# A change to a kernel

A Trainium2 kernel in Tile for eight cores. Each change is traced through the code before it is run; then its result is given, and at the end why.

## The inputs

From the reference program:

~~~python
kernel_name = 'mk_seq_preln_d1_jaxref_r4_5ad24f'
_drawn_inputs = setup_float32
def setup_float32(seed: int=0):
    np.random.seed(seed)
    _w = jnp.asarray
    def _L0_attn_setup():
        import jax, jax.numpy as jnp
        import numpy as np
        EMB = 256
        HEADS = 16
        key = jax.random.key(0)
        ks = jax.random.split(key, 6)
        s = 1.0 / np.sqrt(EMB)
        x = jax.random.normal(ks[0], (2, 512, EMB), dtype=jnp.float32)
        Wk = jax.random.normal(ks[1], (EMB, EMB), dtype=jnp.float32) * s
        Wq = jax.random.normal(ks[2], (EMB, EMB), dtype=jnp.float32) * s
        Wv = jax.random.normal(ks[3], (EMB, EMB), dtype=jnp.float32) * s
        Wo = jax.random.normal(ks[4], (EMB, EMB), dtype=jnp.float32) * s
        bo = jax.random.normal(ks[5], (EMB,), dtype=jnp.float32) * s
        return {'x': x, 'Wk': Wk, 'Wq': Wq, 'Wv': Wv, 'Wo': Wo, 'bo': bo}
    _L0_attn_in = _L0_attn_setup()
    def _L0_ffn_setup():
        import jax, jax.numpy as jnp
        import numpy as np
        B, T, D = (4, 512, 256)
        H, DH, E, SEL = (8, 64, 5, 2)
        def _topk_mask(logits, k):
            _, idx = jax.lax.top_k(logits, k)
            return jnp.sum(jax.nn.one_hot(idx, logits.shape[-1], dtype=logits.dtype), axis=-2)
        key = jax.random.key(0)
        ks = jax.random.split(key, 7)
        s = 0.02
        x = jax.random.normal(ks[0], (B, T, D), dtype=jnp.float32)
        Wq = jax.random.normal(ks[1], (D, H * DH), dtype=jnp.float32) * s
        Wk = jax.random.normal(ks[2], (D, H * DH), dtype=jnp.float32) * s
        Ws = jax.random.normal(ks[3], (D, H * E), dtype=jnp.float32) * s
        Wd = jax.random.normal(ks[4], (D, H * E), dtype=jnp.float32) * s
        Wv = jax.random.normal(ks[5], (E, D, DH), dtype=jnp.float32) * s
        Wo = jax.random.normal(ks[6], (E, DH, D), dtype=jnp.float32) * s
        return {'x': x, 'Wq': Wq, 'Wk': Wk, 'Ws': Ws, 'Wd': Wd, 'Wv': Wv, 'Wo': Wo}
    _L0_ffn_in = _L0_ffn_setup()
    _d = {'L0_attn_x': _L0_attn_in['x'], 'L0_attn_Wk': _L0_attn_in['Wk'], 'L0_attn_Wq': _L0_attn_in['Wq'], 'L0_attn_Wv': _L0_attn_in['Wv'], 'L0_attn_Wo': _L0_attn_in['Wo'], 'L0_attn_bo': _L0_attn_in['bo'], 'L0_ffn_Wq': _L0_ffn_in['Wq'], 'L0_ffn_Wk': _L0_ffn_in['Wk'], 'L0_ffn_Ws': _L0_ffn_in['Ws'], 'L0_ffn_Wd': _L0_ffn_in['Wd'], 'L0_ffn_Wv': _L0_ffn_in['Wv'], 'L0_ffn_Wo': _L0_ffn_in['Wo']}
    _x0 = _d['L0_attn_x']
    _d['L0_attn_x'] = jax.random.normal(jax.random.fold_in(jax.random.key(0), 1), (32, 512, 256), dtype=_x0.dtype)
    del _x0
    return _d
def setup_float32(seed=0):
    import zlib
    import numpy as np
    out = dict(_drawn_inputs(seed))
    spreads = {}
    factors = {'L0_attn_Wk': 2.908,
     'L0_attn_Wq': 2.859,
     'L0_ffn_Wq': 8.0,
     'L0_ffn_Wk': 8.0,
     'L0_ffn_Ws': 6.204,
     'L0_ffn_Wd': 5.668,
     'L0_ffn_Wv': 2.857,
     'L0_ffn_Wo': 2.765}
    for name, (base, spread) in spreads.items():
        noise = np.random.default_rng([zlib.crc32(name.encode()), seed]).standard_normal(out[name].shape)
        drawn = base * np.exp(spread * noise) if base else spread * noise
        out[name] = jnp.asarray(drawn.astype(out[name].dtype))
    for name, factor in factors.items():
        out[name] = (out[name] * factor).astype(out[name].dtype)
    return out
def setup_inputs():
    return {k: jnp.asarray(v).astype(jnp.bfloat16) for k, v in setup_float32(0).items()}
~~~

## The kernel

This version passes the check below.

~~~python
import concourse.tile as tile
import concourse.bass as bass
from concourse import mybir
from concourse.masks import make_identity
dt = mybir.dt
A = mybir.AluOpType
F = mybir.ActivationFunctionType
AX = mybir.AxisListType
BF = dt.bfloat16
FP = dt.float32
HF = dt.float16
NB = 4
def input_shard_spec():
    return {"L0_attn_x": (("core_a", "core_b", "hbm"), None, None)}
def kernel(tc, ins, outs):
    nc = tc.nc
    x = ins["L0_attn_x"]
    out = outs[0]
    eps_ln = 1e-5
    from contextlib import ExitStack
    with ExitStack() as es:
        cst = es.enter_context(tc.sbuf_pool(name="cst", bufs=1))
        b2 = es.enter_context(tc.sbuf_pool(name="b2", bufs=2))
        b3 = es.enter_context(tc.sbuf_pool(name="b3", bufs=3))
        x4 = es.enter_context(tc.sbuf_pool(name="x4", bufs=3))
        pp = es.enter_context(tc.sbuf_pool(name="pp", bufs=6))
        psS = es.enter_context(tc.psum_pool(name="psS", bufs=3))
        psM = es.enter_context(tc.psum_pool(name="psM", bufs=2))
        xt = [cst.tile([128, 4, 256], BF, name=f"x{b}") for b in range(NB)]
        for b in range(1):
            nc.sync.dma_start(out=xt[b][:], in_=x[b].rearrange("(p t) d -> p t d", t=4))
        ident = cst.tile([128, 128], BF, name="ident")
        make_identity(nc, ident[:])
        identh = cst.tile([128, 128], HF, name="identh")
        wnat = {}
        natall = b3.tile([128, 2624], HF, name="PR")[:, 0:2048].bitcast(BF).rearrange("p (w c i) -> p w c i", w=4, c=2)
        for i, n in enumerate(["Wk", "Wq", "Wv", "Wo"]):
            wnat[n] = natall[:, i]
            eng = nc.scalar if i % 2 == 0 else nc.sync
            eng.dma_start(out=wnat[n], in_=ins["L0_attn_" + n][:].rearrange("(c p) i -> p c i", p=128))
        for b in range(1, NB):
            nc.sync.dma_start(out=xt[b][:], in_=x[b].rearrange("(p t) d -> p t d", t=4))
        bo = cst.tile([128, 256], BF, name="bo")
        nc.sync.dma_start(out=bo[:], in_=ins["L0_attn_bo"][:].unsqueeze(0).broadcast_to([128, 256]))
        wq2 = cst.tile([128, 2, 512], BF, name="wq2")
        nc.sync.dma_start(out=wq2[:], in_=ins["L0_ffn_Wq"][:].rearrange("(c p) n -> p c n", p=128))
        wk2 = cst.tile([128, 2, 512], BF, name="wk2")
        nc.sync.dma_start(out=wk2[:], in_=ins["L0_ffn_Wk"][:].rearrange("(c p) n -> p c n", p=128))
        wvg = cst.tile([128, 2, 400], BF, name="wvg")
        for c in range(2):
            nc.sync.dma_start(out=wvg[:, c, 0:320].rearrange("p (e k) -> p e k", e=5),
                              in_=ins["L0_ffn_Wv"][:, 128 * c:128 * c + 128, :].rearrange("e p k -> p e k"))
        nc.sync.dma_start(out=wvg[:, :, 320:360], in_=ins["L0_ffn_Ws"][:].rearrange("(c p) n -> p c n", p=128))
        nc.sync.dma_start(out=wvg[:, :, 360:400], in_=ins["L0_ffn_Wd"][:].rearrange("(c p) n -> p c n", p=128))
        wo2 = cst.tile([128, 3, 256], BF, name="wo2")
        nc.gpsimd.memset(wo2[:, 2, :], 0.0)
        wo2f = ins["L0_ffn_Wo"][:].rearrange("e k d -> (e k) d")
        nc.sync.dma_start(out=wo2[:, 0:2, :], in_=wo2f[0:256, :].rearrange("(c p) d -> p c d", p=128))
        nc.sync.dma_start(out=wo2[0:64, 2, :], in_=wo2f[256:320, :])
        mhalf = cst.tile([128, 4], FP, name="mhalf")
        nc.gpsimd.memset(mhalf[:], -0.5)
        V1 = [cst.tile([128, 4, 336], HF, name=f"V1_{i}") for i in range(2)]
        V2 = [cst.tile([128, 4, 8, 66], HF, name=f"V2_{i}") for i in range(3)]
        for i in range(2):
            nc.gpsimd.memset(V1[i][:, :, 0:288].rearrange("p t (h d) -> p t h d", d=18)[:, :, :, 16:18], 1.0)
            nc.gpsimd.memset(V1[i][:, :, 288:336], 1.0)
        for i in range(3):
            nc.gpsimd.memset(V2[i][:, :, :, 64:66], 1.0)
        R1 = cst.tile([128, NB, 64], FP, name="R1")
        R2 = cst.tile([128, NB, 32], FP, name="R2")
        wT = {}
        pmask = cst.tile([128, 2], FP, name="pmask")
        st = [dict() for _ in range(NB)]
        from contextlib import nullcontext
        hp = nullcontext
        queue = {"D": [], "P": []}
        order = [0]
        def later(eng, chain, cost, fn, deadline=1000, ready=0):
            order[0] += 1
            queue[eng].append((deadline, order[0], chain, ready, cost, fn))
            queue[eng].sort(key=lambda q: q[:2])
        def pop(eng, now):
            seen = set()
            for q in queue[eng]:
                if q[2] not in seen and q[3] <= now:
                    queue[eng].remove(q)
                    q[5]()
                    return q[4]
                seen.add(q[2])
            return 0
        def pending(chain):
            return any(q[2] == chain for e in "DP" for q in queue[e])
        def flush(chain):
            while pending(chain):
                for e in "DP":
                    for q in [q for q in queue[e] if q[2] == chain]:
                        queue[e].remove(q)
                        q[5]()
        def ln_stats(src, n):
            bs = b3.tile([128, n, 6], FP, name=f"bs{n}")
            mv = b3.tile([128, n, 2], FP, name=f"mv{n}")
            for t in range(n):
                nc.vector.bn_stats(bs[:, t, :], src[t])
            for t in range(n):
                nc.vector.bn_aggr(mv[:, t, :], bs[:, t, :])
            ve = b3.tile([128, n], FP, name=f"ve{n}")
            nc.vector.tensor_scalar(ve[:], mv[:, :, 1], eps_ln, None, A.add)
            rs = b3.tile([128, n], FP, name=f"rs{n}")
            nc.gpsimd.tensor_tensor(rs[:], ve[:], mhalf[:, 0:n], A.pow)
            credit["P"] -= 0.25 * n
            return mv, rs
        def ln_apply(src, n, mv, rs, eng):
            xn = b2.tile([128, n, 256], HF, name=f"xn{n}")
            for t in range(n):
                eng.tensor_scalar(xn[:, t, :], src[t], mv[:, t, 0:1], rs[:, t:t + 1], A.subtract, A.mult)
            if eng is nc.gpsimd:
                credit["P"] -= 0.53 * n
            return xn
        credit = {"E": 0.0, "D": 0.0, "P": 0.0}
        def transpose_all(src, n, name):
            tp = psM.tile([128, 2, 128 * n], HF, name="m")
            for k in range(2):
                for t in range(n):
                    nc.tensor.transpose(tp[:, k, 128 * t:128 * t + 128], src[t][:, 128 * k:128 * k + 128], identh[:])
            d = b2.tile([128, 2, 128 * n], HF, name=name)
            with hp():
                nc.vector.tensor_copy(d[:], tp[:])
            return d
        def prep_first():
            def evac(eng, dst, src):
                if eng is nc.scalar:
                    nc.scalar.activation(dst, src, F.Copy)
                else:
                    eng.tensor_copy(dst, src)
            def wtrans(n, eng):
                tp = psM.tile([128, 2, 256], BF, name="m")
                for c in range(2):
                    for k in range(2):
                        nc.tensor.transpose(tp[:, k, 128 * c:128 * c + 128], wnat[n][:, c, 128 * k:128 * k + 128], ident[:])
                t = cst.tile([128, 2, 256], BF, name=f"wT{n}")
                evac(eng, t[:], tp[:])
                wT[n] = t
            src = [xt[0][:, t, :] for t in range(4)]
            bs = b3.tile([128, 4, 6], FP, name="bs4")
            mv = b3.tile([128, 4, 2], FP, name="mv4")
            for t in range(4):
                nc.vector.bn_stats(bs[:, t, :], src[t])
            for t in range(4):
                nc.vector.bn_aggr(mv[:, t, :], bs[:, t, :])
            ve = b3.tile([128, 4], FP, name="ve4")
            nc.vector.tensor_scalar(ve[:], mv[:, :, 1], eps_ln, None, A.add)
            rs = b3.tile([128, 4], FP, name="rs4")
            nc.gpsimd.tensor_tensor(rs[:], ve[:], mhalf[:], A.pow)
            wtrans("Wk", nc.scalar)
            wtrans("Wq", nc.scalar)
            nc.vector.tensor_copy(identh[:], ident[:])
            for par in range(2):
                nc.vector.tensor_reduce(pmask[:, par:par + 1], ident[:].rearrange("p (s two d) -> p s two d", two=2, d=16)[:, :, par, :], AX.XY, A.add)
            wtrans("Wv", nc.scalar)
            wtrans("Wo", nc.scalar)
            nm = b3.tile([128, 4], FP, name="nm4")
            nc.vector.scalar_tensor_tensor(nm[:], mv[:, :, 0], -1.0, rs[:], A.mult, A.mult)
            xn = b2.tile([128, 4, 256], HF, name="xn4")
            for t in range(4):
                nc.vector.tensor_scalar(xn[:, t, :], src[t], rs[:, t:t + 1], nm[:, t:t + 1], A.mult, A.add)
            tp = [psS.tile([128, 512], HF, name="S") for _ in range(2)]
            for t in range(4):
                for k in range(2):
                    nc.tensor.transpose(tp[k][:, 128 * t:128 * t + 128], xn[:, t, 128 * k:128 * k + 128], identh[:])
            xT = b2.tile([128, 2, 512], HF, name="xT1")
            evac(nc.vector, xT[:, 0, :], tp[0][:])
            evac(nc.scalar, xT[:, 1, :], tp[1][:])
            qT = b2.tile([128, 2, 512], HF, name="q1T")
            kT = b2.tile([128, 2, 2, 512], HF, name="k1T")
            for c in range(2):
                kd = b2.tile([128, 512], HF, name="kd")
                for w, dst, eng in (("Wk", kd[:], nc.vector), ("Wq", qT[:, c, :], nc.scalar)):
                    ps = psM.tile([128, 512], FP, name="m")
                    for k in range(2):
                        nc.tensor.matmul(ps[:], wT[w][:, k, 128 * c:128 * c + 128], xT[:, k, :], start=(k == 0), stop=(k == 1))
                    evac(eng, dst, ps[:])
                for par in range(2):
                    nc.vector.tensor_scalar(kT[:, c, par, :], kd[:], pmask[:, par:par + 1], None, A.mult)
            st[0].update(q1=qT, k1=kT)
            return xT
        def prep_first_v(xT):
            for tp in range(2):
                ps = psM.tile([128, 2, 256], FP, name="m")
                for j in range(2):
                    t = 2 * tp + j
                    for k in range(2):
                        nc.tensor.matmul(ps[:, j, :], xT[:, k, 128 * t:128 * t + 128], wT["Wv"][:, k, :], start=(k == 0), stop=(k == 1))
                with hp():
                    nc.vector.tensor_copy(V1[0][:, 2 * tp:2 * tp + 2, 0:288].rearrange("p t (h d) -> p t h d", d=18)[:, :, :, 0:16], ps[:].rearrange("p t (h d) -> p t h d", d=16))
                yield 0.55, 0.6, 0
        def proj(w, xT, j, dst):
            ps = psM.tile([128, 512], FP, name="m")
            for k in range(2):
                nc.tensor.matmul(ps[:], w[:, k, 128 * j:128 * j + 128], xT[:, k, :], start=(k == 0), stop=(k == 1))
            with hp():
                nc.vector.tensor_copy(dst, ps[:])
        def prep1(b):
            src = [xt[b][:, t, :] for t in range(4)]
            mv, rs = ln_stats(src, 4)
            xn = ln_apply(src, 4, mv, rs, nc.gpsimd)
            yield 0, 1.8, 5
            xT = transpose_all([xn[:, t, :] for t in range(4)], 4, "xT1")
            yield 0.6, 0.65, 1
            qT = b2.tile([128, 2, 512], HF, name="q1T")
            kT = b2.tile([128, 2, 2, 512], HF, name="k1T")
            for c in range(2):
                kd = b2.tile([128, 512], HF, name="kd")
                proj(wT["Wk"], xT, c, kd[:])
                for par in range(2):
                    later("D", ("k", b), 0.27, lambda c=c, par=par, kd=kd: nc.vector.tensor_scalar(kT[:, c, par, :], kd[:], pmask[:, par:par + 1], None, A.mult), need[("p", b)])
                yield 0.55, 0.6, 0
                proj(wT["Wq"], xT, c, qT[:, c, :])
                yield 0.55, 0.6, 0
                ps = psM.tile([128, 2, 256], FP, name="m")
                for j in range(2):
                    t = 2 * c + j
                    for k in range(2):
                        nc.tensor.matmul(ps[:, j, :], xT[:, k, 128 * t:128 * t + 128], wT["Wv"][:, k, :], start=(k == 0), stop=(k == 1))
                with hp():
                    nc.vector.tensor_copy(V1[b % 2][:, 2 * c:2 * c + 2, 0:288].rearrange("p t (h d) -> p t h d", d=18)[:, :, :, 0:16], ps[:].rearrange("p t (h d) -> p t h d", d=16))
                yield 0.55, 0.6, 0
            st[b].update(q1=qT, k1=kT)
        def resid(b):
            st[b]["x2"] = x4.tile([128, 4, 256], FP, name="x2")
            for hf in range(2):
                later("P", ("r", b), 1.1, lambda hf=hf: nc.gpsimd.tensor_tensor(st[b]["x2"][:, 2 * hf:2 * hf + 2, :], xt[b][:, 2 * hf:2 * hf + 2, :], bo[:].unsqueeze(1).broadcast_to([128, 2, 256]), A.add), 0)
        def mid(b, hf):
            O1 = st[b]["O1"]
            ts = (2 * hf, 2 * hf + 1)
            if hf == 0:
                resid(b)
                st[b]["mo"] = b3.tile([128, 4, 40, 2], HF, name="mo")
            x2, mo = st[b]["x2"], st[b]["mo"]
            credit["P"] -= pop("P", now[0]) if hf == 0 else 0
            oT = transpose_all([O1[:, t, :] for t in ts], 2, "oT")
            yield 0.3, 0.35, 1
            flush(("r", b))
            ps = psM.tile([128, 2, 256], FP, name="m")
            for j in range(2):
                for k in range(2):
                    nc.tensor.matmul(ps[:, j, :], oT[:, k, 128 * j:128 * j + 128], wT["Wo"][:, k, :], start=(k == 0), stop=(k == 1))
            with hp():
                nc.vector.tensor_tensor(x2[:, ts[0]:ts[1] + 1, :], ps[:], x2[:, ts[0]:ts[1] + 1, :], A.add)
            yield 0.8, 0.6, 0
            src = [x2[:, t, :] for t in ts]
            mv, rs = ln_stats(src, 2)
            yield 0, 1.0, 2
            xn = ln_apply(src, 2, mv, rs, nc.vector)
            yield 0, 0.6, 1
            xT = transpose_all([xn[:, j, :] for j in range(2)], 2, "xT2")
            yield 0.3, 0.35, 1
            xv = b2.tile([128, 2, 320], HF, name="xv")
            gl = b2.tile([128, 2, 16, 5], FP, name="gl")
            for j in range(2):
                ps = psM.tile([128, 400], FP, name="m")
                for k in range(2):
                    nc.tensor.matmul(ps[:], xT[:, k, 128 * j:128 * j + 128], wvg[:, k, :], start=(k == 0), stop=(k == 1))
                with hp():
                    nc.vector.tensor_copy(gl[:, j, :, :], ps[:, 320:400].rearrange("p (g e) -> p g e", e=5))
                    nc.vector.tensor_scalar(xv[:, j, :], ps[:, 0:320], 0.5, None, A.mult)
                yield 0.45, 0.55, 0
            yield 0, 0, 1
            glf = gl[:].rearrange("p t g e -> p (t g) e")
            th = b2.tile([128, 2, 40], FP, name="th")
            nc.scalar.activation(th[:], gl[:, :, 0:8, :], F.Tanh, scale=0.5)
            m1 = b2.tile([128, 32], FP, name="m1")
            eq = b2.tile([128, 32, 5], FP, name="eq")
            m1b = m1[:].unsqueeze(2).broadcast_to([128, 32, 5])
            msk = b2.tile([128, 2, 80], HF, name="msk")
            wv = b2.tile([128, 2, 40, 2], HF, name="wv")
            ch, dl = ("v", b, hf), need[("m", b, hf)]
            def top_a():
                nc.vector.tensor_reduce(m1[:], glf, AX.X, A.max)
                nc.vector.tensor_tensor(eq[:], glf, m1b, A.is_equal)
            def top_b():
                nc.vector.scalar_tensor_tensor(eq[:], eq[:], -1e30, glf, A.mult, A.add)
                nc.vector.tensor_reduce(m1[:], eq[:], AX.X, A.max)
            def top_c():
                nc.vector.tensor_tensor(msk[:].rearrange("p t (g e) -> p (t g) e", e=5), glf, m1b, A.is_ge)
                for j in range(2):
                    nc.vector.scalar_tensor_tensor(wv[:, j, :, :], th[:, j, :].unsqueeze(2).broadcast_to([128, 40, 2]), 1.0,
                                                   msk[:, j, 0:40].unsqueeze(2).broadcast_to([128, 40, 2]), A.add, A.mult)
            later("D", ch, 0.5, top_a, dl)
            later("D", ch, 0.5, top_b, dl)
            later("D", ch, 0.55, top_c, dl)
            if hf == 0:
                st[b]["qk2"] = b3.tile([128, 4, 2, 512], HF, name="qk2")
            qk2 = st[b]["qk2"]
            def vtile(j):
                t = {}
                def alloc():
                    t["pr"] = b3.tile([128, 2624], HF, name="PR")[:, 0:2560].rearrange("p (h e k) -> p h e k", h=8, e=5)
                def adds():
                    pr = t["pr"]
                    e, sp = ("D", 0.45) if (b, hf) == (3, 1) else ("P", 1.1)
                    eng = nc.vector if e == "D" else nc.gpsimd
                    s1 = b2.tile([128, 8, 2, 64], HF, name="s1")
                    s2 = b2.tile([128, 8, 64], HF, name="s2")
                    for hh in range(2):
                        later(e, ch, sp, lambda hh=hh: eng.tensor_tensor(s1[:, 4 * hh:4 * hh + 4], pr[:, 4 * hh:4 * hh + 4, 0:2, :], pr[:, 4 * hh:4 * hh + 4, 2:4, :], A.add), dl)
                    later(e, ch, sp, lambda: eng.tensor_tensor(s2[:], s1[:, :, 0, :], s1[:, :, 1, :], A.add), dl)
                    later(e, ch, sp, lambda: eng.tensor_tensor(V2[b % 3][:, ts[j], :, 0:64], s2[:], pr[:, :, 4, :], A.add), dl)
                moe_prod(lambda: t["pr"], lambda: xv[:, j, :].rearrange("p (e k) -> p e k", e=5).unsqueeze(1).broadcast_to([128, 8, 5, 64]), lambda: wv[:, j, :, :],
                         ch, dl, alloc, adds)
            vtile(0)
            vtile(1)
            later("D", ch, 0.16, lambda: nc.vector.tensor_copy(mo[:, ts[0]:ts[1] + 1], msk[:, :, 40:80].unsqueeze(3).broadcast_to([128, 2, 40, 2])), dl)
            for p in range(4):
                ps = psM.tile([128, 2, 256], FP, name="m")
                for i, w in enumerate((wq2, wk2)):
                    for k in range(2):
                        nc.tensor.matmul(ps[:, i, :], w[:, k, 128 * p:128 * p + 128], xT[:, k, :], start=(k == 0), stop=(k == 1))
                nc.vector.tensor_copy(qk2[:, p, :, 256 * hf:256 * hf + 256], ps[:])
                yield 0.55, 0.6, 0
        def moe_prod(pr, a, w, chain, deadline, before, after):
            def piece(h0, h1):
                if h0 == 0:
                    before()
                nc.vector.tensor_tensor(pr()[:, h0:h1].rearrange("p h e (a b) -> p h e a b", b=2),
                                        a()[:, h0:h1].rearrange("p h e (a b) -> p h e a b", b=2),
                                        w()[:, 5 * h0:5 * h1].rearrange("p (h e) b -> p h e b", e=5).unsqueeze(3).broadcast_to([128, h1 - h0, 5, 32, 2]), A.mult)
                if h1 == 8:
                    after()
            for h0, h1, c in ((0, 3, 0.57), (3, 6, 0.57), (6, 8, 0.4)):
                later("D", chain, c, lambda h0=h0, h1=h1: piece(h0, h1), deadline)
        def fin(b, cc, half, mode):
            O2, mo, x2, y = st[b]["O2"], st[b]["mo"], st[b]["x2"], st[b]["y"]
            src, t_ = {}, {}
            ch = ("f", b, half)
            dl = now[0] + 16
            flush(("v", b, half))
            def prod(t):
                def alloc():
                    pr = src[t] = t_[t] = b3.tile([128, 2624], HF, name="PR")
                    nc.gpsimd.memset(pr[:, 2560:2624], 0.0)
                def after():
                    if mode != "pe":
                        pr = src[t]
                        ss = b2.tile([128, 1344], HF, name="SS")
                        src[t] = ss
                        nc.gpsimd.memset(ss[:, 1280:1344], 0.0)
                        for hh in range(2):
                            later(*(("P", ch, 1.3) if mode == "pool" else ("D", ch, 0.4)), lambda hh=hh: (nc.gpsimd if mode == "pool" else nc.vector).tensor_tensor(ss[:, 640 * hh:640 * hh + 640], pr[:, 640 * hh:640 * hh + 640], pr[:, 1280 + 640 * hh:1280 + 640 * hh + 640], A.add), dl)
                moe_prod(lambda: t_[t][:, 0:2560].rearrange("p (h e k) -> p h e k", h=8, e=5), lambda: O2[:, t, :, :].unsqueeze(2).broadcast_to([128, 8, 5, 64]),
                         lambda: mo[:, t, :, :], ch, dl, alloc, after)
            nh = 8 if mode == "pe" else 4
            t0, t1 = 2 * half, 2 * half + 1
            prod(t0)
            prod(t1)
            yield "wait", ch, 2 if mode == "pool" else 0
            uts = {}
            for t in (t0, t1):
                tp = psM.tile([128, 3, 128], FP, name="m")
                for k in range(3):
                    for h in range(nh):
                        nc.tensor.matmul(tp[:, k, :], src[t][:, 320 * h + 128 * k:320 * h + 128 * k + 128], identh[:], start=(h == 0), stop=(h == nh - 1))
                uT = uts[t] = b3.tile([128, 3, 128], HF, name="uT")
                if b == 3:
                    nc.scalar.activation(uT[:], tp[:], F.Copy)
                else:
                    nc.vector.tensor_copy(uT[:], tp[:])
                yield 0.07 * 3 * nh, 0.5, 1
            ps = psM.tile([128, 2, 256], FP, name="m")
            for t in (t0, t1):
                for k in range(3):
                    nc.tensor.matmul(ps[:, t - t0, :], uts[t][:, k, :], wo2[:, k, :], start=(k == 0), stop=(k == 2))
            nc.vector.tensor_tensor(y[:, t0:t1 + 1, :], ps[:], x2[:, t0:t1 + 1, :], A.add)
            yield 0.8, 0.6, 0
            yield "next"
            ov = out[:].rearrange("(r b) (p t) d -> b p r t d", b=NB, t=4)[b]
            if b >= 2:
                i = 2 * (b - 2) + half
                dst, sem = every3[i], cc.sems[2 + i]
                cc.remote_dma_broadcast_einops(dst[:], y[:, t0:t1 + 1, :].rearrange("p t d -> p (t d)"), remote_sem=sem, repeat="R p f -> S p R f")
                yield 0, 0, 3
                cc.wait_inc(sem, 16, acquire=[dst[:]])
                nc.sync.dma_start(out=ov[:, :, t0:t1 + 1, :], in_=dst[:].rearrange("p r (t d) -> p r t d", t=2))
            elif half == 1:
                cc.remote_dma_broadcast_einops(every[b][:], y[:].rearrange("p t d -> p (t d)"), remote_sem=cc.sems[b], repeat="R p f -> S R p f")
                yield 0, 0, 4
                cc.wait_inc(cc.sems[b], 16, acquire=[every[b][:]])
                nc.sync.dma_start(out=out[:].rearrange("(r b) (p t) d -> b r p (t d)", b=NB, t=4)[b], in_=every[b][:])
        class A1:
            def __init__(self, b, c, par, qt):
                self.b, self.c, self.par, self.qt = b, c, par, qt
            def S(self):
                b, c, par, qt = self.b, self.c, self.par, self.qt
                if "O1" not in st[b]:
                    st[b]["O1"] = b2.tile([128, 4, 256], HF, name="O1")
                qT, kT = st[b]["q1"], st[b]["k1"]
                S = [psS.tile([128, 2, 4, 128], FP, name="S") for _ in range(2)]
                for kt in range(4):
                    for s in range(4):
                        nc.tensor.matmul(S[s // 2][:, s % 2, kt, :], kT[32 * s:32 * s + 32, c, par, 128 * kt:128 * kt + 128],
                                         qT[32 * s:32 * s + 32, c, 128 * qt:128 * qt + 128], start=True, stop=True)
                self.P = []
                for i in range(2):
                    p = pp.tile([128, 2, 4, 128], BF, name="P")
                    nc.scalar.activation(p[:], S[i][:], F.Exp, scale=1.0 / 16.0)
                    self.P.append(p)
            def PV(self):
                b, c, par, qt = self.b, self.c, self.par, self.qt
                acc = psM.tile([128, 4, 64], FP, name="m")
                for s in range(4):
                    h = 8 * c + 2 * s + par
                    for kt in range(4):
                        nc.tensor.matmul(acc[:, s, :], self.P[s // 2][:, s % 2, kt, :], V1[b % 2][:, kt, 18 * h:18 * h + 64],
                                         start=(kt == 0), stop=(kt == 3))
                o = ((c * 2 + par) * 4 + qt) * 4
                r = R1[:, b, o:o + 4]
                dst = st[b]["O1"][:, qt, 128 * c:128 * c + 128].rearrange("p (s two d) -> p s two d", two=2, d=16)[:, :, par, :]
                nc.vector.reciprocal(r, acc[:, :, 16])
                nc.vector.tensor_tensor(dst, acc[:, :, 0:16], r.unsqueeze(2).broadcast_to([128, 4, 16]), A.mult)
        class A2:
            def __init__(self, b, qh, p):
                self.b, self.qh, self.p = b, qh, p
            def S(self):
                b, qh, p = self.b, self.qh, self.p
                if "O2" not in st[b]:
                    st[b]["O2"] = b2.tile([128, 4, 8, 64], HF, name="O2")
                    st[b]["y"] = b3.tile([128, 4, 256], BF, name="y")
                qk2 = st[b]["qk2"]
                self.P = []
                for kh in range(2):
                    S = psS.tile([128, 2, 2, 256], FP, name="S")
                    for k in range(2):
                        for h in range(2):
                            kt = 2 * kh + k
                            nc.tensor.matmul(S[:, h, k, :], qk2[64 * h:64 * h + 64, p, 1, 128 * kt:128 * kt + 128],
                                             qk2[64 * h:64 * h + 64, p, 0, 256 * qh:256 * qh + 256], start=True, stop=True)
                    pt = pp.tile([128, 2, 2, 256], BF, name="P")
                    nc.scalar.activation(pt[:], S[:], F.Exp, scale=0.125)
                    self.P.append(pt)
            def PV(self):
                b, qh, p, P = self.b, self.qh, self.p, self.P
                o = (qh * 4 + p) * 4
                acc = psM.tile([128, 2, 2, 65], FP, name="m")
                for h in range(2):
                    for j in range(2):
                        for kt in range(4):
                            nc.tensor.matmul(acc[:, j, h, :], P[kt // 2][:, h, kt % 2, 128 * j:128 * j + 128], V2[b % 3][:, kt, 2 * p + h, 0:65],
                                             start=(kt == 0), stop=(kt == 3))
                r = R2[:, b, o:o + 4].rearrange("p (t s) -> p t s", t=2)
                with hp():
                    nc.vector.reciprocal(r, acc[:, :, :, 64])
                    nc.vector.tensor_tensor(st[b]["O2"][:, 2 * qh:2 * qh + 2, 2 * p:2 * p + 2, :], acc[:, :, :, 0:64],
                                            r.unsqueeze(3).broadcast_to([128, 2, 2, 64]), A.mult)
        a1 = lambda b: [("a1", b, A1(b, c, par, qt)) for qh in range(2) for c in range(2) for par in range(2) for qt in (2 * qh, 2 * qh + 1)]
        a2 = lambda b: [("a2", b, A2(b, qh, p)) for qh in range(2) for p in range(4)]
        phases = a1(0) + a1(1) + a2(0) + a1(2) + a2(1)[:4] + a1(3) + a2(1)[4:] + a2(2) + a2(3)
        LAG = 2
        now = [0]
        need = {}
        for i, (kind, b, ph) in enumerate(phases):
            for key in ([("p", b)] if kind == "a1" else [("m", b, 0), ("m", b, 1)]):
                need.setdefault(key, i if kind == "a1" else i - 3)
        every = [nc.dram_tensor(f"ev{b}", [8, 128, 1024], BF) for b in range(2)]
        every3 = [cst.tile([128, 8, 512], BF, name=f"ev3_{i}") for i in range(4)]
        with tc.collective(replica_groups=[list(range(8))], shared_outs=[e[:] for e in every + every3], sems=6) as cc:
            threads = []
            done = set()
            def start(key, gen, delay):
                threads.append([key, gen, now[0] + delay, need.get(key, now[0] + 20), None, 0])
                threads.sort(key=lambda t: t[3])
            def step(th):
                try:
                    r = next(th[1])
                    if r == "next":
                        fins.pop(0)
                        if fins:
                            start(*fins[0])
                        return 0, 0
                    if r[0] == "wait":
                        th[4], th[5] = r[1], r[2]
                        return 0, 0
                    pe, dve, delay = r
                    th[2] = now[0] + delay
                    return pe, dve
                except StopIteration:
                    threads.remove(th)
                    done.add(th[0])
                    if th[0] == ("p", 0):
                        start(("p", 1), prep1(1), 3)
                    return 0, 0
            def ready(th):
                if th[4] is not None:
                    if pending(th[4]):
                        return False
                    th[4], th[2] = None, now[0] + th[5]
                return th[2] <= now[0]
            fins = []
            a2done = set()
            def aux():
                while credit["E"] > 0 and credit["D"] > 0:
                    for th in threads:
                        if ready(th):
                            pe, dve = step(th)
                            credit["E"] -= pe
                            credit["D"] -= dve
                            if dve:
                                credit["D"] -= pop("D", now[0])
                            break
                    else:
                        break
                for e in "DP":
                    while credit[e] > 0:
                        c = pop(e, now[0])
                        if not c:
                            break
                        credit[e] -= c
            def finish(key):
                while fins and fins[0][0] == key:
                    th = [t for t in threads if t[0] == key][0]
                    if th[4] is not None:
                        flush(th[4])
                        th[4] = None
                    step(th)
            def drain(key):
                while key not in done:
                    th = [t for t in threads if t[0] == key][0]
                    if th[4] is not None:
                        flush(th[4])
                        th[4] = None
                    step(th)
            with tc.manual_schedule(engines={mybir.EngineType.PE, mybir.EngineType.Activation, mybir.EngineType.DVE, mybir.EngineType.Pool}):
                xT0 = prep_first()
                start(("p", 0), prep_first_v(xT0), 0)
                n = len(phases)
                i = -1
                while i < n + LAG or threads:
                    i += 1
                    now[0] = i
                    credit["E"] = min(credit["E"], 0.3) + 0.85
                    credit["D"] = min(credit["D"], 0.6) + 2.2
                    credit["P"] = min(credit["P"], 0.6) + 1.9
                    if i < n:
                        kind, b, ph = phases[i]
                        for key in ([("p", b)][:b] if kind == "a1" else [("m", b, 0), ("m", b, 1)]):
                            drain(key)
                        if kind == "a2":
                            while fins and fins[0][0][1] <= b - 2:
                                finish(fins[0][0])
                        if kind == "a1":
                            flush(("k", b))
                        ph.S()
                    j = i - LAG
                    if i == 1:
                        drain(("p", 0))
                    if 0 <= j < n:
                        kind, b, ph = phases[j]
                        if kind == "a2":
                            for hf in range(2):
                                flush(("v", b, hf))
                        credit["D"] -= pop("D", now[0])
                        ph.PV()
                        credit["D"] -= 0.25 if kind == "a1" else 0.45
                        credit["D"] -= pop("D", now[0])
                        if kind == "a1" and ph.qt % 2 == 1 and ph.c == 1 and ph.par == 1:
                            start(("m", b, ph.qt // 2), mid(b, ph.qt // 2), 1)
                            if ph.qt == 3 and b < 2:
                                start(("p", b + 2), prep1(b + 2), 1)
                        if kind == "a2" and ph.p == 3:
                            fins.append((("f", b, ph.qh), fin(b, cc, ph.qh, "pool" if b == 0 else "dve" if b == 1 else "pe"), 1))
                            if len(fins) == 1:
                                start(*fins[0])
                    aux()
~~~

## The check

Each version is built for the chip and then run in the instruction-level simulator with its race detector on. The run must end, and the outputs must be finite and agree with the reference within bounds. A version can fail by a data race, a semaphore race, a deadlock, NaN or inf, wrong values, a read of memory that it has not written, or a refusal by the build. The simulator fills memory that was never written with NaN and refuses most reads of bytes that still belong to an earlier tile. Tile gives a tile its slot at its first write; tiles of one tag take their slots in the order in which the code first writes them, while other ready work may be reordered; a deadlock over slots is found when the kernel is built.

## Change 1, to the kernel above

~~~diff
--- before.py
+++ after.py
@@ -66,6 +66,9 @@
             nc.gpsimd.memset(V1[i][:, :, 288:336], 1.0)
         for i in range(3):
             nc.gpsimd.memset(V2[i][:, :, :, 64:66], 1.0)
+        SS = [cst.tile([128, 1344], HF, name=f"SS{i}") for i in range(2)]
+        for i in range(2):
+            nc.gpsimd.memset(SS[i][:, 1280:1344], 0.0)
         R1 = cst.tile([128, NB, 64], FP, name="R1")
         R2 = cst.tile([128, NB, 32], FP, name="R2")
         wT = {}
@@ -249,9 +252,13 @@
             yield 0.8, 0.6, 0
             src = [x2[:, t, :] for t in ts]
             mv, rs = ln_stats(src, 2)
-            yield 0, 1.0, 2
-            xn = ln_apply(src, 2, mv, rs, nc.vector)
-            yield 0, 0.6, 1
+            if b < 3:
+                xn = ln_apply(src, 2, mv, rs, nc.gpsimd)
+                yield 0, 1.0, 4
+            else:
+                yield 0, 1.0, 2
+                xn = ln_apply(src, 2, mv, rs, nc.vector)
+                yield 0, 0.6, 1
             xT = transpose_all([xn[:, j, :] for j in range(2)], 2, "xT2")
             yield 0.3, 0.35, 1
             xv = b2.tile([128, 2, 320], HF, name="xv")
@@ -297,7 +304,7 @@
                     t["pr"] = b3.tile([128, 2624], HF, name="PR")[:, 0:2560].rearrange("p (h e k) -> p h e k", h=8, e=5)
                 def adds():
                     pr = t["pr"]
-                    e, sp = ("D", 0.45) if (b, hf) == (3, 1) else ("P", 1.1)
+                    e, sp = ("D", 0.45) if (b, ts[j]) == (3, 3) else ("P", 1.1)
                     eng = nc.vector if e == "D" else nc.gpsimd
                     s1 = b2.tile([128, 8, 2, 64], HF, name="s1")
                     s2 = b2.tile([128, 8, 64], HF, name="s2")
@@ -337,13 +344,13 @@
             def prod(t):
                 def alloc():
                     pr = src[t] = t_[t] = b3.tile([128, 2624], HF, name="PR")
-                    nc.gpsimd.memset(pr[:, 2560:2624], 0.0)
+                    if mode == "pe":
+                        nc.vector.memset(pr[:, 2560:2624], 0.0)
                 def after():
                     if mode != "pe":
                         pr = src[t]
-                        ss = b2.tile([128, 1344], HF, name="SS")
+                        ss = SS[t % 2]
                         src[t] = ss
-                        nc.gpsimd.memset(ss[:, 1280:1344], 0.0)
                         for hh in range(2):
                             later(*(("P", ch, 1.3) if mode == "pool" else ("D", ch, 0.4)), lambda hh=hh: (nc.gpsimd if mode == "pool" else nc.vector).tensor_tensor(ss[:, 640 * hh:640 * hh + 640], pr[:, 640 * hh:640 * hh + 640], pr[:, 1280 + 640 * hh:1280 + 640 * hh + 640], A.add), dl)
                 moe_prod(lambda: t_[t][:, 0:2560].rearrange("p (h e k) -> p h e k", h=8, e=5), lambda: O2[:, t, :, :].unsqueeze(2).broadcast_to([128, 8, 5, 64]),
@@ -422,8 +429,8 @@
             def S(self):
                 b, qh, p = self.b, self.qh, self.p
                 if "O2" not in st[b]:
-                    st[b]["O2"] = b2.tile([128, 4, 8, 64], HF, name="O2")
-                    st[b]["y"] = b3.tile([128, 4, 256], BF, name="y")
+                    st[b]["O2"] = b3.tile([128, 4, 8, 64], HF, name="O2")
+                    st[b]["y"] = b2.tile([128, 4, 256], BF, name="y")
                 qk2 = st[b]["qk2"]
                 self.P = []
                 for kh in range(2):
@@ -465,7 +472,7 @@
             threads = []
             done = set()
             def start(key, gen, delay):
-                threads.append([key, gen, now[0] + delay, need.get(key, now[0] + 20), None, 0])
+                threads.append([key, gen, now[0] + delay, need.get(key, now[0] + 24), None, 0])
                 threads.sort(key=lambda t: t[3])
             def step(th):
                 try:
@@ -535,16 +542,13 @@
                 while i < n + LAG or threads:
                     i += 1
                     now[0] = i
-                    credit["E"] = min(credit["E"], 0.3) + 0.85
-                    credit["D"] = min(credit["D"], 0.6) + 2.2
+                    credit["E"] = min(credit["E"], 0.3) + 1.0
+                    credit["D"] = min(credit["D"], 0.6) + 2.3
                     credit["P"] = min(credit["P"], 0.6) + 1.9
                     if i < n:
                         kind, b, ph = phases[i]
                         for key in ([("p", b)][:b] if kind == "a1" else [("m", b, 0), ("m", b, 1)]):
                             drain(key)
-                        if kind == "a2":
-                            while fins and fins[0][0][1] <= b - 2:
-                                finish(fins[0][0])
                         if kind == "a1":
                             flush(("k", b))
                         ph.S()
@@ -565,7 +569,7 @@
                             if ph.qt == 3 and b < 2:
                                 start(("p", b + 2), prep1(b + 2), 1)
                         if kind == "a2" and ph.p == 3:
-                            fins.append((("f", b, ph.qh), fin(b, cc, ph.qh, "pool" if b == 0 else "dve" if b == 1 else "pe"), 1))
+                            fins.append((("f", b, ph.qh), fin(b, cc, ph.qh, "pool" if b < 3 else "pe"), 1))
                             if len(fins) == 1:
                                 start(*fins[0])
                     aux()
~~~

### Trace

1. The hunks in order.
   - Two `SS{i}` tiles go into `cst`; their columns 1280:1344 are zeroed once.
   - `mid` runs `ln_apply` on `nc.gpsimd` for b<3, with one yield of delay 4 (tag `xn2`).
   - `adds` uses DVE only for (b, tile) = (3,3); tile (3,2) moves to Pool (tags `s1`, `s2`, `V2`).
   - The `PR` tail memset happens only in mode "pe", on DVE; `ss` becomes `SS[t % 2]` and its per-tile memset goes.
   - `O2` goes from `b2` to `b3`, and `y` from `b3` to `b2`.
   - The default thread deadline becomes `now[0] + 24`; credits E and D rise to 1.0 and 2.3.
   - The forced `finish` of batches up to b-2 is removed.
   - `fin` uses "pool" for b=1 and b=2 as well.

2. Space. `O2` gains a slot of 4·8·64·2 = 4096 B, `y` loses 2048 B, and SS costs 2·2688 B as before. Per partition, rounded to 32 B:
   - `cst`: xt 8192, ident+identh 512, bo 512, wq2+wk2 4096, wvg 1600, wo2 1536, V1 5376, V2 12672, R1+R2 1536, wT 4096, every3 32768, SS 5376, two small tiles 64. Sum 78336.
   - `b2`: 25152 per slot with `y`, twice: 50304.
   - `b3`: PR 5248, statistics 384, mo 640, qk2 8192, uT 768, O2 4096 = 19328, three times: 57984.
   - `x4` 12288, `pp` 12288.

   The total is 211200 B. The Trainium skill's SBUF page gives 224 KiB less 16 KiB of scratch, about 208 KiB. The margin is about 1,600 B. Tight, but it fits; keeping `y` at three slots would not.

3. Does the zero tail of `SS` stay valid? The writes are `ss[:, 640 * hh:640 * hh + 640]`, hh=0,1, so 0:1280. The PE reads `320 * h + 128 * k` for 128 columns with nh=4; the largest end is 960+256+128 = 1344. Columns 1280:1344 are written only by the early memset. For h<3, k=2 the upper 64 rows hold the next head's data; `wo2[:, 2, :]` is zeroed in rows 64:128, so these are finite numbers times zero. Every byte read is written under the same tile.

4. Reuse of `SS`. fin(b,0) uses t=0,1 and fin(b,1) t=2,3, so SS[0], SS[1] again. The next fin starts only at `yield "next"`, after both PE loops of the former are emitted. The WAR edges point backwards in the code, and Tile tracks them.

5. `PR` without its tail memset. In pool mode the Pool adds read at most 1280+640+640 = 2560, which the three product pieces fill. In "pe" mode h=7, k=2 ends at 2240+256+128 = 2624, and `nc.vector.memset(pr[:, 2560:2624], 0.0)` precedes the first piece in `before()`. No unwritten byte is read.

6. Operand legality. The moved `ln_apply` reads x2 (fp32, SBUF), `mv`, `rs`, and writes `xn` (SBUF). GpSimd has no PSUM operand here. The Pool adds are SBUF only. `xn` is written before `transpose_all` in the same generator, and the yield only shapes emission. The GPSIMD page warns that consecutive Pool instructions are no barrier between cores: `rs` is read in the partitions where the same core wrote it, and Tile adds semaphores.

7. `y` with two slots. y[2] is first written in fin(2,0), and needs the broadcast of y[0], emitted in fin(0,1) just after "next". The fins run strictly in sequence, so fin(1,0) and fin(1,1) lie between. y[3] against y[1] has fin(2,0) and fin(2,1) between. This closes.

8. `O2` without the forced finish. Phases: a2(0) 32–39, a1(2) 40–55, a2(1) 56–59 and 76–79, a1(3) 60–75, a2(2) 80–87, a2(3) 88–95. With three slots, O2[2] needs no release. O2[3] is first written at i=90 and needs the products of fin(0,0) and fin(0,1), which are appended at i=37 and i=41. Nothing forces them now, but nearly fifty trips lie between. Similarly x2[3] is written from about i=70 and needs the last read in fin(0,1), about thirty trips after its start. The old forced call first acted on fin(0) at i=80, so it never protected x2[3].

9. Can the loop leave work behind? It ends at `i < n + LAG or threads`. Each "next" starts the following fin, and a waiting thread goes on once `pending` is empty, as aux pops both queues. v chains are flushed in the PV trips or at fin. fin(3,1) is reached, and six semaphores (0, 1, 2+0..3) have one broadcast each. The removed block contained no wait.

10. Is there a slot cycle through `PR`, now that fin(1) and fin(2) add on Pool? PR has three slots. If all three held PRs still lacked their Pool adds while a v chain put one more product on DVE, and those adds stood on Pool behind the adds of that product, the fourth product would wait for an add behind it on Pool. The overlaps, by estimate:
   - f(0,0), about i=38, against v(1,1), whose products come about 43–44: the first tile's adds cost 2.6 against 1.9 credit a trip, so they are out by about 41–42.
   - f(1,0), registered about 62–63 with deadline about 79, against v(2,1) with deadline 77. mid(2,1) starts at 58, and the delay 4 puts its products near 66–68. v(2,0)'s 8.8 of Pool work is out near 63, and f's first tile near 65–66. The first slot is released in code before the fourth product, by a trip or two.
   - f(1,1), about i=82, against v(3,1), deadline 85, whose second product is near 86–87. v(3,0)'s Pool work ends about 81, f's first tile about 84–85. Tile (3,3) is added on DVE.

   Whole load: Pool about 126 of 186 credits, DVE about 178 of 225. The order holds in these estimates, though not by construction.

11. A related cycle: a DVE product blocked on a slot, then a `pow` or `ln_apply` on Pool that needs later DVE statistics, then the add that frees the slot. It needs Pool three tiles behind DVE. A DVE tile costs 1.54 of 2.3 minus other work; a Pool tile 4.4 of 1.9. Chains hold two tiles, with the top-k pieces and evacuations between, so a lag of three looks unlikely. Not excluded.

12. `s1` across engines: for (3,1), tile 2 writes on Pool and tile 3 on DVE. In either write order a slot's former tile belongs to (3,0), whose Pool adds lie earlier in the same deadline order. Nothing closes a ring. `V2[b % 3]` columns for the two tiles are disjoint.

13. Weighing. Data, zero tails, `y` and space close. The riskiest access is the DVE product that first writes the fourth `PR` while Pool adds of a fin are outstanding; `credit["P"] = min(credit["P"], 0.6) + 1.9` together with the delay of 4 keeps the adds ahead by the estimate. A pass is forecast, with a slot deadlock at build as the chief alternative.

Verdict before the run: it passes the check (chance of passing: 74 in 100).

### Result

The version deadlocked.

~~~text
concourse.bass_interp.DeadlockException: Deadlock detected!
Tile x2_3989 (needed by I-3991, InstTensorTensor from kernel.py::234) is waiting for a slot of tag 'x2' (without tag= or offset=, a tile's tag is its name) of pool 'x4' (bufs=3); all of that tag's slots are held by x2_1665, x2_2903, x2_883.
Tile m_4103 (needed by I-4104, InstMatmult from kernel.py::368) is waiting for a slot of tag 'm' (without tag= or offset=, a tile's tag is its name) of pool 'psM' (bufs=2); all of that tag's slots are held by m_4045, m_4084.
If the tiles on a line above must be live at the same time, raise bufs= for their tag or give some of them another tag.
Core 0, ins I-4002, InstTensorTensor from kernel.py::234 deadlocked waiting for instruction I-3991, InstTensorTensor from kernel.py::234 to start in instruction I-4002
Core 0, ins I-4050, InstTensorTensor from kernel.py::251 deadlocked waiting for instruction I-3991, InstTensorTensor from kernel.py::234 to complete in instruction I-4050
Core 0, ins I-4053, InstBNStats from kernel.py::106 deadlocked waiting for instruction I-4050, InstTensorTensor from kernel.py::251 to complete in instruction I-4053
Core 0, ins I-4054, InstBNStats from kernel.py::106 deadlocked waiting for instruction I-4050, InstTensorTensor from kernel.py::251 to complete in instruction I-4054
Core 0, ins I-4054, InstBNStats from kernel.py::106 deadlocked waiting for instruction I-4053, InstBNStats from kernel.py::106 to start in instruction I-4054
Core 0, ins I-4055, InstBNStatsAggregate from kernel.py::108 deadlocked waiting for instruction I-4053, InstBNStats from kernel.py::106 to complete in instruction I-4055
Core 0, ins I-4055, InstBNStatsAggregate from kernel.py::108 deadlocked waiting for instruction I-4054, InstBNStats from kernel.py::106 to start in instruction I-4055
Core 0, ins I-4056, InstBNStatsAggregate from kernel.py::108 deadlocked waiting for instruction I-4055, InstBNStatsAggregate from kernel.py::108 to start in instruction I-4056
[cut]
~~~

## Trying a fix

Step 8 saw this edge but dismissed it. At line 234 `resid(3)` first writes x2_3989 on Pool; x2_883, x2_1665 and x2_2903 are batches 0 to 2. The add at 251 (I-4050) waits for I-3991 and blocks DVE. Line 368 belongs to `fin`; m_4103 waits there on m_4045 and m_4084. Likely this is fin(0,1), whose later `y` add on DVE is x2_883's last read; the message is cut. fin(0,1) starts only at the former's "next"; from trip 54 on, `now[0] + 24` ranks it behind both batch-2 mids, deadline 77. Likely that set it off. `mid(3,0)` must wait until `fins` holds no batch-0 entry. A fourth `x2` slot needs 4096 B against about 1,600; forced `finish` could put Pool adds ahead of those freeing `PR`.

~~~diff
--- before.py
+++ after.py
@@ -236,4 +236,6 @@
             O1 = st[b]["O1"]
             ts = (2 * hf, 2 * hf + 1)
+            while fins and fins[0][0][1] <= b - 3:
+                yield 0, 0, 1
             if hf == 0:
                 resid(b)
~~~

Every batch-0 read of `x2` is now emitted before `resid(3)` is queued, which also settles O2[3], since `drain` of batch 3's mids precedes a2(3). No space is added. mid(3,0), started at trip 69, should slip a few trips and still precede mid(3,1) at 78. Risks are an endless `drain` at trip 88 if fin(0,1) starved, and a slot ring through `PR` as v(3,0) moves later. Both look unlikely, so a pass is favoured. Chance of passing: 73 in 100.

The patched version passed the check.

The run confirms that holding `mid(3, ...)` back until batch 0 has left `fins` removes the deadlock; the patched version was not run on a chip. It cures the fault and keeps the whole change, `now[0] + 24` included, giving up some overlap of the batch-3 mids with batch 0's finals. The loop added to `mid` changes nothing unless a batch-0 entry is still in `fins` when a batch-3 mid reaches it, so the pass also shows that batch 0 was late there. It does not prove that the late one was fin(0,1) rather than fin(0,0), nor which line delayed it; both are guesses of the try. The slots of `PR` still rest on pacing, a place to mend.

## Why change 1 failed

The rule comes from the message and the code: the last read of the oldest tile of a rotating tag, and everything that this read waits for, must not stand behind the first write that needs its slot, or behind an instruction that waits for that write, on an engine whose code order is kept. Before the change no line forced this for `x2`; credits and deadlines did. With +20, f(0,0), started at i=37, got 57, ahead of ("p",3) at 60; with +24 it gets 61, behind. More Pool work in the change likely adds delay.

On a chip. The build stops while the instructions are being ordered, so no program exists and nothing reaches a chip.

The trace in hindsight. Step 8 went wrong: "Similarly x2[3] is written from about i=70 and needs the last read in fin(0,1), about thirty trips after its start." It named the right pair, then took the append at i=41 for a start, though fin(0,1) starts only when fin(0,0) yields "next". Its remark that the old `finish` call, first active at i=80, never protected x2[3] is right; but it did not ask what did.

Step 10 dates f(1,0) near 62–63, which cannot hold: f(1,0) starts only when batch 0 has left `fins`, and batch 0 was still there when mid(3,0) was first stepped, at i=70 or later. Its `PR` cycle is not what the message reports, and the patched version keeps those lines and passes. Step 13 ranked that one highest and forecast a pass; its alternative, a slot deadlock, was right in kind but came over another tag. Step 2's sum of 211200 B recounts correctly.

To carry over. When a change moves a deadline or credit in a hand-ordered emitter, compare the new deadline with every competing thread's, counting from the real start. For each rotating tag, find the line that forces the oldest tile's last read out before the next first write, or show that neither the read nor anything it waits for stands behind that write or its dependents.
